# A change to a kernel

A Trainium2 kernel in raw Bass. Each change is traced through the code before it is run; then its result is given, and at the end why.

## The inputs

From the reference program:

~~~python
kernel_name = 'mk_gnn_preln_d2_gnn_r64_59b6d0'
~~~

The reference program's inputs, by name, type and shape:

~~~text
x: float32 [100000, 64]
src: int32 [50000]
dst: int32 [50000]
edge_attr_32: float32 [50000, 32]
L0_gnn_u: float32 [16, 1]
L0_gnn_W1: float32 [97, 128]
L0_gnn_b1: float32 [128]
L0_gnn_W2: float32 [128, 64]
L0_gnn_b2: float32 [64]
L1_gnn_W: float32 [64, 64]
L1_gnn_b: float32 [64]
~~~

## The kernel

This version passes the check below. Parts that the changes do not touch are left out, as marked.

~~~python
from contextlib import ExitStack
import concourse.bass as bass
from concourse import mybir
F32 = mybir.dt.float32
I32 = mybir.dt.int32
U32 = mybir.dt.uint32
BF16 = mybir.dt.bfloat16
F16 = mybir.dt.float16
ALU = mybir.AluOpType
ACT = mybir.ActivationFunctionType
AX = mybir.AxisListType
P = 128
N = 100000
E = 50000
FE = 32
D = 64
HID = 128
EPS = 1e-5
COLS = 512
POS = P * COLS
BT = 4
BLK = BT * P
BLOCKS = -(-E // BLK)
PAIRS = BLOCKS // 2
STEP = 1024
# ... lines 26 to 35 stand in the diff
PAD = GROUPS * UNIT
DUMMY = STEP
ROWS = BLOCKS * STEP + DUMMY
# ... lines 39 to 44 left out
XRING = 8
HRING = 2
# ... lines 47 to 57 stand in the diff
    T = nc.dram_tensor("node_table", [ROWS, D], F32).ap()
    rows_src = nc.dram_tensor("rows_src", [3, POS], F32).ap()
    rows_dst = nc.dram_tensor("rows_dst", [1, POS], F32).ap()
    recs = [nc.dram_tensor(f"records{s}", [(BLOCKS + 1) * BLK, REC], F32).ap() for s in range(2)]
    with ExitStack() as ctx:
        def sb(name, shape, dt=F32):
            return ctx.enter_context(nc.sbuf_tensor(name, shape, dt))
        def ps(name, shape):
            return ctx.enter_context(nc.psum_tensor(name, shape, F32))
        def sem(name):
            return ctx.enter_context(nc.semaphore(name))
        def several(name, k):
            return [sem(f"{name}_{b_}") for b_ in range(k)]
        def two(name):
            return several(name, 2)
        ident = sb("ident", [P, P])
        one = sb("one", [P, P])
        one_b = sb("one_b", [P, P], BF16)
# ... lines 76 to 80 left out
        prow_i = sb("prow_i", [P, P], I32)
        flip = sb("flip", [P, 7, P])
        psign_i = sb("psign_i", [P, 1], I32)
# ... lines 84 to 92 stand in the diff
        limit_i = sb("limit_i", [1, GROUPS], I32)
        limit = sb("limit", [1, GROUPS])
# ... lines 95 to 99 left out
        w2_s = sb("w2_s", [P, D])
        b2_bc = sb("b2_bc", [P, D])
        w_s = sb("w_s", [D, 2 * D])
        b_bc = sb("b_bc", [P, D])
        wb_s = sb("wb_s", [D + 1, D])
        wd = sb("wd", [P, 2, D])
# ... lines 106 to 113 stand in the diff
        c_bc = sb("c_bc", [P, D])
        relub = sb("relub", [P, D])
        node_i = sb("node_i", [P, COLS], I32)
# ... lines 117 to 129 left out
        side_in = sb("side_in", [P, 2])
        row_f = sb("row_f", [1, P])
# ... lines 132 to 139 stand in the diff
        gi = [sb(f"gi{s}", [P, COLS], I32) for s in range(2)]
        share = sb("share", [P, COLS])
        sx = sb("sx", [P, COLS], I32)
# ... lines 143 to 145 left out
        bound = sb("bound", [P, SPAN])
        bound_u = sb("bound_u", [P, SPAN])
# ... lines 148 to 154 stand in the diff
        start_row = [sb(f"start_row{s}", [1, GROUPS], I32) for s in range(2)]
        start_f = sb("start_f", [1, GROUPS])
# ... lines 157 to 160 left out
        source_i = sb("source_i", [P, BT], I32)
        stage_i = sb("stage_i", [P, BT], I32)
        c_rows = [sb(f"c_rows{b_}", [96, 2 * BLK]) for b_ in range(2)]
# ... lines 164 to 174 stand in the diff
        mv = [sb(f"mv{b_}", [P, BT, 2]) for b_ in range(2)]
        sd = [sb(f"sd{b_}", [P, BT]) for b_ in range(2)]
        rstd = [sb(f"rstd{b_}", [P, BT]) for b_ in range(2)]
        nmr = [sb(f"nmr{b_}", [P, BT]) for b_ in range(2)]
# ... lines 179 to 185 stand in the diff
        p_m = [ps(f"p_m{b_}", [P, BLK]) for b_ in range(2)]
# ... lines 187 to 194 stand in the diff
        s_v = sem("vector_step")
        s_src = sem("src_loaded")
# ... lines 197 to 207 left out
        s_base = sem("starts_summed")
# ... lines 209 to 223 left out
        pool_blocks = sem("pool_blocks")
        pe_blocks = sem("pe_blocks")
# ... lines 226 to 237 stand in the diff
        d_in = [two(f"dense_in{s}") for s in range(2)]
        d_out = [several(f"dense_out{s}", ORING) for s in range(2)]
        stat_ok, var_ok, sd_ok, rstd_ok = sem("stat_ok"), sem("var_ok"), sem("sd_ok"), sem("rstd_ok")
        norm_ok, h_ok, ht_ok, hts_ok = sem("norm_ok"), sem("h_ok"), sem("ht_ok"), sem("hts_ok")
        g_dense_in, g_dense_ok, g_dense_out = two("g_dense_in"), two("g_dense_ok"), two("g_dense_out")
        g_row_in, g_row_ok, g_sent = two("g_row_in"), two("g_row_ok"), two("g_sent")
# ... lines 244 to 250 stand in the diff
        for k in range(10, 17):
            turn_from.append(moves % 2)
# ... lines 253 to 257 left out
        block = ctx.enter_context(nc.Block())
        def as_row(c):
# ... lines 260 to 274 stand in the diff
                return at.rearrange("(b p t) d -> p b (t d)", b=2, p=P)
            return at.rearrange("(s p) d -> p s d", p=P)
        def looped_rows(table, m):
            return table[bass.ds(STEP * m, STEP), :].rearrange("(q p t) d -> p q (t d)", p=P, t=2)
        def buf_rows(tile, b_=0):
            return tile[:, b_, :].rearrange("p (q r) -> p q r", q=4)
        def pair_rows(tile, side):
            if side == 0:
# ... lines 283 to 289 stand in the diff
            sp.wait_ge(s_pad, 1)
            full = HALF_E // COLS
# ... lines 292 to 296 left out
            for to, of in ((0, 0), (1, 2), (2, 1)):
                sp.dma_start(w1_s[FE * to:FE * (to + 1), :], W1[FE * of:FE * (of + 1), :]).then_inc(s_w, 16)
# ... lines 299 to 301 left out
            sp.dma_start(w2_s[:, :], W2).then_inc(s_w, 16)
# ... lines 303 to 305 left out
            sp.dma_start(b_bc[:, :], b.partition_broadcast(P)).then_inc(s_w, 16)
# ... lines 307 to 315 left out
            for s in range(2):
                sp.dma_start(recs[s][BLOCKS * BLK:, :].rearrange("(p t) r -> p (t r)", t=BT), pad_rec[:, 0:BT * REC]).then_inc(s_tail, 16)
            for t in (T, out):
                sp.dma_start(t[BLOCKS * STEP:ROWS, :].rearrange("(p c) d -> p (c d)", p=P), pad_rec[:, :]).then_inc(s_tail, 16)
# ... lines 320 to 326 left out
            def windows(side, m):
                g = BLOCKS * side + m
                starts = start_row[side][0:1, PER * m:PER * (m + 1) if side == 0 else PER * m + PER // 2]
                _, at = nc.values_load_multi_w_load_instructions(starts, engines=[mybir.EngineType.SP], min_val=0, max_val=E,
# ... lines 331 to 353 left out
            for k in range(2):
                for r in range(3):
                    sp.dma_start(c_rows[k][FE * r:FE * (r + 1), :],
                                 rows_src[r, 2 * BLK * k:2 * BLK * (k + 1)].partition_broadcast(FE)).then_inc(rows_in[k], 16)
            for n in range(BLOCKS + SRC_PUT + 2):
                if n == SRC_WIN:
                    sp.wait_ge(s_preset, WRING)
# ... lines 361 to 368 left out
            for b_ in range(ORING):
                sp.wait_ge(d_out[0][b_], 16 * ((PAIRS - 1 - b_) // ORING + 1))
            sp.sem_inc(table_ok, 1)
            sp.wait_ge(s_fast, 1)
            with sp.If(sp.value_load(fast[0:1, 0:1], min_val=0, max_val=1)):
# ... lines 374 to 380 left out
                for b_ in range(ORING):
                    sp.wait_ge(d_out[1][b_], 16 * ((PAIRS - 1 - b_) // ORING + 1))
            with sp.Else():
                def dense(side, table, to):
                    def step(n):
# ... lines 386 to 392 left out
                        sp.dma_start(looped_rows(to, n), buf_rows(dout[0])).then_inc(g_dense_out[side], 16)
                        sp.wait_ge(g_dense_out[side], 16 * (n + 1))
                        sp.sem_inc(sp_steps, 1)
                    with nc.sync.Fori(0, BLOCKS - 1) as n:
                        step(n)
# ... lines 398 to 408 stand in the diff
                    sp.wait_ge(rec_out[slot], 16 * ((BLOCKS - 1 - slot) // RRING + 1))
# ... lines 410 to 422 left out
                with nc.sync.Fori(0, BLOCKS) as n:
                    sp.dma_start(c_rows[0][0:D, 0:BLK], rows_dst[0, bass.ds(BLK * n, BLK)].partition_broadcast(D)).then_inc(g_c, 16)
                    sp.wait_ge(g_rec, n + 1)
                    sp.dma_start(recs[1][bass.ds(BLK * n, BLK), 0:D].rearrange("(p t) d -> p t d", t=BT), whole[:, :, :]).then_inc(g_stored, 16)
# ... lines 427 to 430 left out
        def _(pool):
            g = nc.gpsimd
            step = [0]
            def link(ins):
                step[0] += 1
                ins.then_inc(s_pool, 1)
                pool.wait_ge(s_pool, step[0])
# ... lines 438 to 440 left out
            for m in range(7):
                g.iota(flip[:, m, :].bitcast(I32), [[2 ** (6 - m), P]], base=64, channel_multiplier=0).then_inc(s_flip, 1)
            pool.wait_ge(s_flip, 7)
            link(g.memset(dn_i[:, :], PAD))
            g.memset(ds_i[:, :], 0).then_inc(s_dpad, 1)
# ... lines 446 to 475 left out
            g.tensor_copy(ds_f[:, :], ds_i[:, :]).then_inc(s_dplane, 1)
# ... lines 477 to 480 left out
            pool.wait_ge(s_signs, SPAN)
            link(g.tensor_scalar(less[:, 1:SPAN + 1], signs[:, :], 0.5, COLS / 2, ALU.mult, ALU.add))
            g.tensor_tensor(in_group[:, :], less[:, 1:SPAN + 1], less[:, 0:SPAN], ALU.subtract).then_inc(s_above, 1)
# ... lines 484 to 489 left out
            link(g.tensor_tensor(over[:, 0:LAST], start_f[:, 1:LAST + 1], start_f[:, 0:LAST], ALU.subtract))
# ... lines 491 to 504 stand in the diff
                    pool.wait_ge(turned, n - XRING + 1)
                for t in range(BT):
                    g.indirect_dma_start(
                        out=xa[n % XRING][:, t, 0:FE], out_offset=None, in_=edge_attr,
                        in_offset=bass.IndirectOffsetOnAxis(ap=gi[0][:, BT * n + t:BT * n + t + 1], axis=0)).then_inc(gathered[n % XRING], 16)
            def gather_x(n):
                k = BLOCKS + n
                if n < XRING:
                    pool.wait_ge(turned, k - XRING + 1)
                else:
                    pool.wait_ge(h_ok, n - XRING + 1)
                for t in range(BT):
                    g.indirect_dma_start(
                        out=xa[k % XRING][:, t, :], out_offset=None, in_=T,
                        in_offset=bass.IndirectOffsetOnAxis(ap=gi[1][:, BT * n + t:BT * n + t + 1], axis=0)).then_inc(gathered[k % XRING], 16)
# ... lines 520 to 525 stand in the diff
                pool.wait_ge(table_ok, 1)
                for n in range(BLOCKS):
                    gather_x(n)
            with pool.Else():
                def scatter(side, table):
                    with g.Fori(0, BLOCKS) as n:
                        pool.wait_ge(g_row_ok[side], n + 1)
                        pool.sem_inc(pool_blocks, 1)
                        for t in range(BT):
                            g.indirect_dma_start(
                                out=table, out_offset=bass.IndirectOffsetOnAxis(ap=stage_i[:, t:t + 1], axis=0),
                                in_=whole[:, t, :], in_offset=None, compute_op=ALU.add).then_inc(g_sent[side], 16)
                    pool.wait_ge(g_sent[side], 16 * BT * BLOCKS)
                scatter(0, T)
                with g.Fori(0, BLOCKS) as n:
                    pool.wait_ge(g_edge, n + 1)
                    pool.sem_inc(pool_blocks, 1)
                    for t in range(BT):
                        g.indirect_dma_start(
                            out=source_i[:, t:t + 1], out_offset=None, in_=src.rearrange("(e a) -> e a", a=1),
                            in_offset=bass.IndirectOffsetOnAxis(ap=stage_i[:, t:t + 1], axis=0)).then_inc(g_source, 16)
                    pool.wait_ge(g_source, 16 * BT * (n + 1))
                    pool.sem_inc(pool_blocks, 1)
                    for t in range(BT):
                        g.indirect_dma_start(
                            out=xa[0][:, t, :], out_offset=None, in_=T,
                            in_offset=bass.IndirectOffsetOnAxis(ap=source_i[:, t:t + 1], axis=0)).then_inc(g_x, 16)
                scatter(1, out)
        @block.scalar
        def _(act):
# ... lines 556 to 572 left out
            act.wait_ge(s_base, 1)
# ... lines 574 to 577 left out
            def scale_attr(n):
                act.wait_ge(gathered[n % XRING], 16 * BT * (n // XRING + 1))
# ... lines 580 to 583 left out
            def upper_windows(m):
                g = BLOCKS + m
                starts = start_row[1][0:1, PER * m + PER // 2:PER * (m + 1)]
                _, at = nc.values_load_multi_w_load_instructions(starts, engines=[mybir.EngineType.Activation], min_val=0, max_val=E,
                                                                 skip_runtime_bounds_check_because="each start is a count of rows, lowered to its limit on the chip")
                for n in range(AHEAD + 1) if m == 0 else [min(m + AHEAD, BLOCKS - 1)]:
                    stored = BLOCKS + n
                    act.wait_ge(rec_out[stored % RRING], 16 * (stored // RRING + 1))
                act.wait_ge(expanded, g - WRING + 1)
                for q in range(PER // 2):
                    s.dma_start(win[g % WRING][0:WP, PER // 2 + q, :], recs[1][bass.ds(at[q], WP), :]).then_inc(win_in[g % WRING], 16)
            def load_rows(k):
                act.wait_ge(feats_ok, 2 * k - 2)
                for r in range(3):
                    s.dma_start(c_rows[k % 2][FE * r:FE * (r + 1), :],
                                rows_src[r, 2 * BLK * k:2 * BLK * (k + 1)].partition_broadcast(FE)).then_inc(rows_in[k % 2], 16)
            def hidden(n):
                act.wait_ge(z_ok, n + 1)
                if n >= 2:
# ... lines 603 to 622 stand in the diff
            act.wait_ge(s_pt[0], 15)
# ... lines 624 to 635 left out
            for n in range(BLOCKS + SRC_REC):
# ... lines 637 to 642 left out
                if n == 3:
                    act.wait_ge(s_base, 2)
                    for h, row in enumerate(p_s[0]):
# ... lines 646 to 655 stand in the diff
                s.activation(sd[n % 2][:, :], mv[n % 2][:, :, 1], ACT.Sqrt, bias=eps_t[:, :]).then_inc(sd_ok, 1)
# ... lines 657 to 665 left out
            def take_turned(n):
# ... lines 667 to 669 left out
                s.copy(agg[n % 2][:, :], p_g[n % 2][:, 0:2 * P]).then_inc(hts_ok, 1)
            act.wait_ge(s_fast, 1)
            with act.If(act.value_load(fast[0:1, 0:1], min_val=0, max_val=1)):
                for n in range(BLOCKS + DST_WIN):
                    if valid(n - 1):
                        normalize(n - 1)
                    if valid(n):
# ... lines 677 to 687 stand in the diff
            with act.Else():
# ... lines 689 to 697 left out
        def _(dve):
            step = [0]
            v = nc.vector
            def link(ins):
                step[0] += 1
                ins.then_inc(s_v, 1)
                dve.wait_ge(s_v, step[0])
# ... lines 705 to 715 left out
            def row_of_empty():
                dve.wait_ge(s_w, 192)
                link(v.scalar_tensor_tensor(bias_z[:, :], w1u[:, :], u_s[:, 0:1], b1_s[:, :], ALU.mult, ALU.add))
                v.tensor_scalar(r0[:, :], bias_z[:, :].to_broadcast([P, P]), 0.0, None, ALU.max).then_inc(s_r0, 1)
# ... lines 720 to 732 left out
            def three_parts(row, at):
                link(v.tensor_copy(part_b[0][:, :], row[:, :]))
                link(v.tensor_tensor(part_f[0][:, :], row[:, :], part_b[0][:, :], ALU.subtract))
                link(v.tensor_copy(part_b[1][:, :], part_f[0][:, :]))
                link(v.tensor_tensor(part_f[1][:, :], part_f[0][:, :], part_b[1][:, :], ALU.subtract))
                link(v.tensor_scalar(part_f[1][:, :], part_f[1][:, :], ident[:, at + 2:at + 3], None, ALU.mult))
                link(v.scalar_tensor_tensor(part_f[2][:, :], part_b[1][:, :], ident[:, at + 1:at + 2], part_f[1][:, :], ALU.mult, ALU.add))
                link(v.scalar_tensor_tensor(part_f[1][:, :], part_b[0][:, :], ident[:, at + 0:at + 1], part_f[2][:, :], ALU.mult, ALU.add))
# ... lines 741 to 754 stand in the diff
                link(v.tensor_copy(low_node[:, :], low_node_i[:, 0:1]))
                link(v.tensor_scalar(bound_u[:, :], span_f[:, :], low_node[:, 0:1], None, ALU.add))
                v.tensor_scalar(bound[:, :], bound_u[:, :], float(UNIT), UNIT / 2 - 0.5, ALU.mult, ALU.add).then_inc(s_bound, 1)
            def rows_above():
                for k in range(SPAN):
                    v.tensor_scalar(above[:, k, :], group_of[:, :], bound_u[:, k:k + 1], None, ALU.is_gt)
                dve.wait_ge(s_signs, SPAN * 2)
                link(v.tensor_scalar(less[:, 1:SPAN + 1], signs[:, :], 0.5, COLS / 2, ALU.mult, ALU.add))
                v.tensor_tensor(in_group[:, :], less[:, 1:SPAN + 1], less[:, 0:SPAN], ALU.subtract).then_inc(s_above, 1)
# ... lines 764 to 771 left out
            def beside_turn(t):
# ... lines 773 to 788 left out
                elif t == 7:
                    weights_turned()
# ... lines 791 to 799 stand in the diff
                    dve.wait_ge(s_rows1, 1)
                    v.reduce_sum(wrong[0:1, 1:2], over[:, 0:LAST], AX.X)
# ... lines 802 to 820 left out
            def sort(to_turn, turned_by, beside=lambda t: None):
# ... lines 822 to 839 left out
                def exchange_halves(d, of=None, half_of=None, last=False, turned_next=False):
# ... lines 841 to 848 left out
                    first, _ = pairs(first_b, d)
                    apart, _ = pairs(apart_b, d)
# ... lines 851 to 907 left out
            def prepare(side, ka, kb):
# ... lines 909 to 925 left out
                if side == 0:
# ... lines 927 to 932 left out
                    v.tensor_scalar(hb[:, :], ha[:, :], -1.0, 1.0, ALU.mult, ALU.add).then_inc(s_row, 1)
# ... lines 934 to 952 left out
            def scans(n):
# ... lines 954 to 961 left out
                first = carry[:, 0:1] if n == 0 else feats[(n - 1) % 2][:, BLK - 1:BLK]
                v.tensor_tensor_scan(f[0:64, :], c[0:64, at:at + BLK], p_g[n % 2][0:64, :], first[0:64],
# ... lines 964 to 1006 stand in the diff
                if b_ == 0:
# ... lines 1008 to 1010 left out
                to = p_e[side][m % len(p_e[side])]
                if side == 0:
                    ins = v.tensor_tensor(dout[pair_ % ORING][:, b_, :], to[:, :], din[pair_ % 2][:, b_, :], ALU.add)
# ... lines 1014 to 1019 stand in the diff
                if valid(n - SRC_ADD):
# ... lines 1021 to 1032 stand in the diff
                    group_starts()
                    v.reduce_sum(wrong1[:, :], wrong[:, :], AX.X).then_inc(s_wrong, 1)
                if n == 5:
                    dve.wait_ge(s_wsum, 1)
                    v.tensor_scalar(fast[:, :], p_u[0:1, COLS - 1:COLS], 0.0, None, ALU.is_equal).then_inc(s_fast, 1)
# ... lines 1038 to 1040 left out
            with dve.If(dve.value_load(fast[0:1, 0:1], min_val=0, max_val=1)):
                def moments(n):
                    k = BLOCKS + n
                    dve.wait_ge(gathered[k % XRING], 16 * BT * (k // XRING + 1))
# ... lines 1045 to 1051 left out
                def norm(n):
# ... lines 1053 to 1057 left out
                    v.scalar_tensor_tensor(nmr[n % 2][:, :], mv[n % 2][:, :, 0], -1.0, rstd[n % 2][:, :],
                                           ALU.mult, ALU.mult).then_inc(norm_ok, 1)
                for n in range(BLOCKS + DST_ADD):
                    if valid(n):
# ... lines 1062 to 1073 stand in the diff
                        add_dense(1, n - DST_ADD)
            with dve.Else():
                step[0] = links
                dve.wait_ge(s_col, 2)
                def dense(side, row):
                    def step(n, parts=1):
                        dve.wait_ge(g_dense_in[side], 16 * (n + parts))
                        v.tensor_tensor(dout[0][:, 0, :].rearrange("p (q d) -> p q d", d=D),
                                        din[0][:, 0, :].rearrange("p (q d) -> p q d", d=D),
                                        row[:, :].unsqueeze(1).to_broadcast([P, 2 * BT, D]), ALU.add).then_inc(g_dense_ok[side], 1)
# ... lines 1084 to 1086 left out
                        step(n)
                    step(BLOCKS - 1, parts=2 if side == 0 else 1)
# ... lines 1089 to 1100 stand in the diff
                permute(sx, 3, 7)
                dense(0, c_bc)
# ... lines 1103 to 1113 left out
                with v.Fori(0, BLOCKS) as n:
                    v.tensor_copy(stage_i[:, :], gi[1][:, bass.ds(BT * n, BT)]).then_inc(g_edge, 1)
# ... lines 1116 to 1127 left out
                    v.scalar_tensor_tensor(nmr[0][:, :], mv[0][:, :, 0], -1.0, rstd[0][:, :], ALU.mult, ALU.mult).then_inc(g_norm, 1)
# ... lines 1129 to 1131 left out
                    v.tensor_tensor_scan(gagg[0:D, :], c_rows[0][0:D, 0:BLK], p_g[0][0:D, :], carry[0:D, 0:1],
                                         ALU.mult, ALU.add).then_inc(g_agg, 1)
                    dve.wait_ge(g_agg, n + 1)
                    v.tensor_copy(carry[0:D, :], gagg[0:D, BLK - 1:BLK]).then_inc(g_carry, 1)
                    dve.wait_ge(g_y, n + 1)
                    v.scalar_tensor_tensor(whole[:, :, :], p_m[0][:, 0:BT * D].rearrange("p (t d) -> p t d", d=D), 0.0,
                                           relub[:, :].unsqueeze(1).to_broadcast([P, BT, D]),
                                           ALU.max, ALU.subtract).then_inc(g_rec, 1)
# ... lines 1140 to 1145 left out
        def _(pe):
            mm = nc.tensor.matmul
# ... lines 1148 to 1174 left out
            turn_columns(p_z[1], dn_f).then_inc(s_dturn, 1)
            def between_turns(t):
                if t == 7:
                    sum_starts(1, 1)
                elif t == 5:
                    pe.wait_ge(s_r0, 1)
                    mm(p_g[0][:, 0:D], r0[:, :], w2_s[:, :], start=True, stop=True)
                    tr(p_g[1][:, 0:D], w_s[:, :], ident[0:D, 0:D]).then_inc(s_pw, 1)
            def index_turns(side):
# ... lines 1184 to 1187 left out
                mm(p_u[:, 259:260], shifted[:, 2:P + 2], side_out[:, 1:2], start=True, stop=True).then_inc(s_pt[side], 1)
# ... lines 1189 to 1191 left out
            tr(p_u[0:1, 0:P], rowmax[:, :], ident[:, :]).then_inc(s_pt[0], 1)
            pe.wait_ge(s_tt[0], 18)
            mm(p_u[:, 256:257], pmax[0:1, 0:P], one[0:1, 0:1], start=True, stop=True).then_inc(s_pt[0], 1)
# ... lines 1195 to 1212 left out
            def layer1(n):
                if n >= 2:
                    pe.wait_ge(hid_ok, n - 1)
                    keep_busy(p_z[n % 2])
                pe.wait_ge(feats_ok, n + 1)
# ... lines 1218 to 1228 stand in the diff
                ring = p_e[side]
                to = ring[m % len(ring)]
                if side == 1 or m >= 2:
                    pe.wait_ge(added, max(k - len(ring) + 1, BLOCKS * side))
                    if side == 0:
                        keep_busy(to)
# ... lines 1235 to 1252 stand in the diff
                if valid(n + 1):
                    turn_attr(n + 1)
                if n == 2:
                    sum_starts(0, 2)
                if n == 5:
                    pe.wait_ge(s_wrong, 1)
                    mm(p_u[0:1, COLS - 1:COLS], wrong1[:, 0:1], one[:, 0:1], start=True, stop=True).then_inc(s_wsum, 1)
# ... lines 1260 to 1266 left out
            with pe.If(pe.value_load(fast[0:1, 0:1], min_val=0, max_val=1)):
                def turn_h(n):
# ... lines 1269 to 1271 left out
                    for h in range(2):
                        last = tr(p_g[n % 2][:, P * h:P * (h + 1)], hn[n % 2][:, 2 * h:2 * h + 2, :].rearrange("p t d -> p (t d)"), ident[:, :])
                    last.then_inc(ht_ok, 1)
# ... lines 1275 to 1283 stand in the diff
                    if valid(n - DST_EXP):
                        expand(1, n - DST_EXP)
# ... lines 1286 to 1322 left out
~~~

## The check

Each version is built for the chip and then run in the instruction-level simulator with its race detector on. The run must end, and the outputs must be finite and agree with the reference within bounds. A version can fail by a data race, a semaphore race, a deadlock, NaN or inf, wrong values, a read of memory that it has not written, or a refusal by the build. The simulator fills memory that was never written with NaN and refuses most reads of bytes that still belong to an earlier tile.

## Change 1, to the kernel above

~~~diff
--- before.py
+++ after.py
@@ -26,10 +26,10 @@
 UNIT = 128
 PER = 8
 WP = 112
-CONST = (125, 122)
+CONST = (126, 127)
 AHEAD = 2
-REC = 98
-KEY = 96
+REC = 66
+KEY = 64
 GROUPS = 800
 SPAN = 12
 LAST = BLOCKS * PER
@@ -47,11 +47,12 @@
 RRING = 4
 WRING = 4
 ORING = 3
-SRC_REC, SRC_WIN, SRC_HOT, SRC_EXP, SRC_ADD, SRC_PUT = 2, 5, 7, 8, 9, 11
-DST_TAKE, DST_CONV, DST_UP, DST_REC, DST_WIN, DST_HOT, DST_EXP, DST_ADD, DST_PUT = 2, 3, 4, 5, 9, 11, 12, 13, 15
+SRC_REC, SRC_WIN, SRC_HOT, SRC_EXP, SRC_ADD, SRC_PUT = 1, 4, 6, 7, 8, 10
+DST_TAKE, DST_CONV, DST_REC, DST_WIN, DST_HOT, DST_EXP, DST_ADD, DST_PUT = 2, 3, 4, 8, 10, 11, 12, 14
 assert BLOCKS % 2 == 0 and N <= BLOCKS * STEP and PAD % STEP == 0
 assert HALF_E < 2 ** LOW and LOW_TOP < 255 * 256 and PAD + HIGH_ADD < 2 ** 17
 assert BT * REC <= DUMMY // P * D
+assert HRING * STEP <= SPAN * GROUPS // 2
 def valid(n):
     return 0 <= n < BLOCKS
 def build(nc, x, src, dst, edge_attr, u, W1, b1, W2, b2, W, b, out):
@@ -84,9 +85,9 @@
         psign = sb("psign", [P, 1])
         eps_t = sb("eps_t", [P, 1])
         shifted = sb("shifted", [P, P + 2])
-        node_i16 = sb("node_i16", [P, 2 * UNIT], I32)
         node_of = sb("node_of", [P, 2 * UNIT], BF16)
         base_i = sb("base_i", [P, GROUPS], I32)
+        node_i16 = base_i[:, 0:2 * UNIT]
         base_f = sb("base_f", [P, GROUPS])
         group_of = sb("group_of", [P, GROUPS], F16)
         span_f = sb("span_f", [P, SPAN])
@@ -106,8 +107,7 @@
         bias_z = sb("bias_z", [P, 1])
         r0 = sb("r0", [P, P])
         c_neg = sb("c_neg", [P, D])
-        c3 = [sb(f"c3_{s}", [P, D], BF16) for s in range(2)]
-        mask = [sb(f"mask{s}", [P, 1]) for s in range(2)]
+        added_rows = sb("added_rows", [P, D])
         nc3 = sb("nc3", [P, BT, D], BF16)
         part_b = [sb(f"part_b{q}", [P, D], BF16) for q in range(2)]
         part_f = [sb(f"part_f{q}", [P, D]) for q in range(3)]
@@ -132,8 +132,6 @@
         rowmax = sb("rowmax", [P, 1])
         pmax = sb("pmax", [1, P + 1])
         carry_p = sb("carry_p", [P, 1])
-        dn_i = sb("dn_i", [P, COLS], I32)
-        ds_i = sb("ds_i", [P, COLS], I32)
         dn_f = sb("dn_f", [P, COLS])
         ds_f = sb("ds_f", [P, COLS])
         pair = sb("pair", [P, 2], I32)
@@ -148,7 +146,9 @@
         signs = sb("signs", [P, SPAN])
         less = sb("less", [P, SPAN + 1])
         in_group = sb("in_group", [P, SPAN], F16)
-        above = sb("above", [P, SPAN, GROUPS], F16)
+        shared = sb("shared", [P, SPAN * GROUPS], F16)
+        above = shared[:, :].rearrange("p (k g) -> p k g", g=GROUPS)
+        shared_f = shared[:, :].bitcast(F32)
         sign_out = sb("sign_out", [P, COLS])
         over = sb("over", [1, GROUPS])
         over2 = sb("over2", [1, GROUPS])
@@ -164,11 +164,12 @@
         feats = [sb(f"feats{b_}", [96, BLK]) for b_ in range(2)]
         carry = sb("carry", [96, 1])
         hid = [sb(f"hid{b_}", [P, BLK]) for b_ in range(2)]
+        dn_i, ds_i = hid[0][:, :].bitcast(I32), hid[1][:, :].bitcast(I32)
         rec = [sb(f"rec{b_}", [P, BT, REC]) for b_ in range(RRING)]
         win = [sb(f"win{b_}", [P, 8, REC]) for b_ in range(WRING)]
-        rest = [sb(f"rest{b_}", [P, BT, D]) for b_ in range(2)]
-        rel = [sb(f"rel{b_}", [P, 8, 2], BF16) for b_ in range(2)]
-        oneh = [[sb(f"oneh{s}_{b_}", [P, *shape, UNIT], BF16) for b_ in range(HRING)] for s, shape in enumerate(((PER // 2, 3), (PER,)))]
+        rel = [sb(f"rel{b_}", [P, PER]) for b_ in range(2)]
+        hot0 = [sb(f"oneh{b_}", [P, PER // 2, 3, UNIT]) for b_ in range(HRING)]
+        hot1 = [shared_f[:, STEP * b_:STEP * (b_ + 1)].rearrange("p (s n) -> p s n", n=UNIT) for b_ in range(HRING)]
         din = [sb(f"din{b_}", [P, 2, BLK]) for b_ in range(2)]
         dout = [sb(f"dout{b_}", [P, 2, BLK]) for b_ in range(ORING)]
         stat = [sb(f"stat{b_}", [P, BT, 6]) for b_ in range(2)]
@@ -179,7 +180,6 @@
         hn = [sb(f"hn{b_}", [P, BT, D]) for b_ in range(2)]
         agg = [sb(f"agg{b_}", [P, 2 * P]) for b_ in range(2)]
         whole = sb("whole", [P, BT, D])
-        part = sb("part", [P, BT, D])
         gagg = sb("gagg", [D + 1, BLK])
         p_g = [ps(f"p_g{b_}", [P, BLK]) for b_ in range(2)]
         p_z = [ps(f"p_z{b_}", [P, BLK]) for b_ in range(2)]
@@ -187,8 +187,9 @@
         p_t = ps("p_t", [P, COLS])
         p_u = ps("p_u", [P, COLS])
         p_e = [[p_t, p_u], [p_t, p_u, p_z[1]]]
-        p_d = [p_m, [p_m[0], p_m[1], p_z[0]]]
+        p_d = [[p_m[0]], [p_m[0], p_z[0]]]
         p_s = [(p_t, p_u), p_m]
+        nodes = p_m[1][:, 0:2 * UNIT]
         s_w = sem("weights_loaded")
         s_const = sem("constants_made")
         s_pool = sem("pool_step")
@@ -226,12 +227,13 @@
         sp_steps = sem("sp_steps")
         s_r0 = sem("r0_ready")
         s_preset = sem("windows_preset")
+        s_preset1 = sem("dst_onehots_preset")
         s_start = sem("src_starts_ready")
         gathered = several("gathered", XRING)
         rows_in = two("rows_in")
         scaled, turned, scanned, feats_ok = sem("scaled"), sem("turned"), sem("scanned"), sem("feats_ok")
         z_ok, hid_ok, m_ok = sem("z_ok"), sem("hid_ok"), sem("m_ok")
-        upper_ok, rest_ok, middle_ok, lower_ok = sem("upper_ok"), sem("rest_ok"), sem("middle_ok"), sem("lower_ok")
+        copied = sem("records_copied")
         rec_out = several("rec_out", RRING)
         win_in = several("win_in", WRING)
         rel_ok, hot_ok, expanded, added = sem("rel_ok"), sem("hot_ok"), sem("expanded"), sem("added")
@@ -244,7 +246,6 @@
         g_pad, g_dst_in, g_rows_stored = sem("g_pad"), sem("g_dst_in"), sem("g_rows_stored")
         g_edge, g_source, g_x = sem("g_edge"), sem("g_source"), sem("g_x")
         g_stat, g_var, g_sd, g_rstd = sem("g_stat"), sem("g_var"), sem("g_sd"), sem("g_rstd")
-        g_part = sem("g_part")
         g_norm, g_h, g_ht, g_c = sem("g_norm"), sem("g_h"), sem("g_ht"), sem("g_c")
         g_agg, g_carry, g_y, g_rec, g_stored = sem("g_agg"), sem("g_carry"), sem("g_y"), sem("g_rec"), sem("g_stored")
         turn_from, moves = [], 9 * 10 // 2
@@ -260,15 +261,11 @@
             return c.rearrange("(a n) -> a n", a=1)
         def as_rows(c):
             return c.rearrange("(p j) -> p j", j=COLS)
-        def words(tile):
-            return tile[:, :, :].rearrange("p s w -> p (s w)").bitcast(BF16).rearrange("p (s w) -> p s w", w=2 * REC)
         def win_count(k):
             return sum(16 * PER // (2 if j < BLOCKS else 1) for j in range(k % WRING, k + 1, WRING))
         def delta(k):
             side, n = divmod(k, BLOCKS)
             return p_d[side][n % len(p_d[side])][:, 0:BT * D].rearrange("p (t d) -> p t d", d=D)
-        high_half = [t[:, :, :].rearrange("p t d -> p (t d)").bitcast(BF16).rearrange("p (t d w) -> p t d w", t=BT, w=2)[:, :, :, 1] for t in rest]
-        rec_words, win_words = [words(t) for t in rec], [words(t) for t in win]
         def rows_of(table, side, k):
             at = table[STEP * 2 * k:STEP * (2 * k + 2), :]
             if side == 0:
@@ -283,7 +280,7 @@
                 return tile[:, :, :]
             return tile[:, :, :].rearrange("p b (s d) -> p (b s) d", d=D)
         left = N - (BLOCKS - 1) * STEP - 512
-        def rec_rows(side, n, width=REC):
+        def rec_rows(side, n):
             return recs[side][BLK * n:BLK * (n + 1), :].rearrange("(p t) r -> p (t r)", t=BT)
         @block.sync
         def _(sp):
@@ -398,11 +395,7 @@
                     step(BLOCKS - 1)
                 def load_records(side):
                     with nc.sync.Fori(0, BLOCKS) as n:
-                        if side == 0:
-                            sp.dma_start(rec[0][:, :, :].rearrange("p t r -> p (t r)"),
-                                         recs[side][bass.ds(BLK * n, BLK), :].rearrange("(p t) r -> p (t r)", t=BT)).then_inc(g_row_in[side], 16)
-                        else:
-                            sp.dma_start(rec[0][:, :, 0:D], recs[side][bass.ds(BLK * n, BLK), 0:D].rearrange("(p t) d -> p t d", t=BT)).then_inc(g_row_in[side], 16)
+                        sp.dma_start(rec[0][:, :, 0:D], recs[side][bass.ds(BLK * n, BLK), 0:D].rearrange("(p t) d -> p t d", t=BT)).then_inc(g_row_in[side], 16)
                         sp.wait_ge(g_sent[side], 16 * BT * (n + 1))
                         sp.sem_inc(sp_steps, 1)
                 for slot in range(RRING):
@@ -491,14 +484,12 @@
             link(g.tensor_scalar(over[:, 0:LAST], over[:, 0:LAST], float(WP), None, ALU.is_gt))
             g.tensor_tensor(over[:, 0:LAST], over[:, 0:LAST], over2[:, 0:LAST], ALU.add).then_inc(s_rows1, 1)
             pool.wait_ge(s_wts, 1)
-            for t in oneh[0]:
+            for t in hot0:
                 link(g.memset(t[96:P, :, :, :], 0.0))
-                link(g.tensor_copy(t[96:P, :, 0:2, :], mask[0][96:P, 0:1].unsqueeze(2).unsqueeze(3).to_broadcast([P - 96, PER // 2, 2, UNIT])))
-            for t in oneh[1]:
-                link(g.tensor_copy(t[96:P, :, :], mask[1][96:P, 0:1].unsqueeze(2).to_broadcast([P - 96, PER, UNIT])))
-            for r, (t, w) in enumerate(zip(win, win_words)):
+                link(g.tensor_copy(t[96:P, :, 0:2, :], ident[96:P, CONST[0]:CONST[0] + 1].unsqueeze(2).unsqueeze(3).to_broadcast([P - 96, PER // 2, 2, UNIT])))
+            for r, t in enumerate(win):
                 link(g.memset(t[96:P, :, :], 0.0))
-                g.tensor_copy(w[96:P, :, 0:D], c3[1][96:P, :].unsqueeze(1).to_broadcast([P - 96, 8, D])).then_inc(s_preset, 1)
+                g.tensor_copy(t[96:P, :, 0:D], added_rows[96:P, :].unsqueeze(1).to_broadcast([P - 96, PER, D])).then_inc(s_preset, 1)
                 pool.wait_ge(s_preset, r + 1)
             def gather_attr(n):
                 if n >= XRING:
@@ -520,6 +511,12 @@
             pool.wait_ge(s_gi, 1)
             for n in range(BLOCKS):
                 gather_attr(n)
+            for b_ in range(XRING):
+                pool.wait_ge(gathered[b_], 16 * BT * len(range(b_, BLOCKS, XRING)))
+            pool.wait_ge(s_base, 2)
+            for r, t in enumerate(hot1):
+                g.tensor_copy(t[96:P, :, :], ident[96:P, CONST[1]:CONST[1] + 1].unsqueeze(2).to_broadcast([P - 96, PER, UNIT])).then_inc(s_preset1, 1)
+                pool.wait_ge(s_preset1, r + 1)
             pool.wait_ge(s_fast, 1)
             with pool.If(pool.value_load(fast[0:1, 0:1], min_val=0, max_val=1)):
                 pool.wait_ge(s_dcols, 1)
@@ -603,20 +600,16 @@
                     act.wait_ge(m_ok, n - 1)
                 s.activation(hid[n % 2][:, :].rearrange("p (t n) -> p n t", n=P), p_z[n % 2][:, :].rearrange("p (n t) -> p n t", t=BT),
                              ACT.Relu, bias=bias_z[:, :]).then_inc(hid_ok, 1)
-            def upper(k):
+            def record(side, n):
+                k = BLOCKS * side + n
                 act.wait_ge(m_ok, k + 1)
                 if k >= RRING:
                     act.wait_ge(rec_out[k % RRING], 16 * (k // RRING))
-                s.copy(rec_words[k % RRING][:, :, 0:D], delta(k)).then_inc(upper_ok, 1)
-            def middle(side, n):
-                k = BLOCKS * side + n
-                act.wait_ge(rest_ok, k + 1)
                 s.copy(rec[k % RRING][:, :, KEY], rn[side][:, BT * n:BT * (n + 1)])
-                s.copy(rec_words[k % RRING][:, :, D:2 * D], high_half[k % 2]).then_inc(middle_ok, 1)
+                s.copy(rec[k % RRING][:, :, 0:D], delta(k)).then_inc(copied, 1)
             def store_rec(side, n):
                 k = BLOCKS * side + n
-                act.wait_ge(middle_ok, k + 1)
-                act.wait_ge(lower_ok, k + 1)
+                act.wait_ge(copied, k + 1)
                 s.dma_start(rec_rows(side, n), rec[k % RRING][:, :, :].rearrange("p t r -> p (t r)")).then_inc(rec_out[k % RRING], 16)
             def from_columns(to, of):
                 return s.copy(to[:, :].rearrange("c (n t) -> c t n", t=BT), of[:, :].rearrange("c (t n) -> c t n", n=P))
@@ -646,10 +639,7 @@
                         last = s.copy(start_f[:, 400 * h:400 * (h + 1)], row[0:1, 0:400])
                     last.then_inc(s_near, 1)
                 if valid(n - SRC_REC):
-                    middle(0, n - SRC_REC)
-                if valid(n - 1):
-                    upper(n - 1)
-                if valid(n - SRC_REC):
+                    record(0, n - SRC_REC)
                     store_rec(0, n - SRC_REC)
             def deviation(n):
                 act.wait_ge(var_ok, n + 1)
@@ -677,11 +667,8 @@
                         deviation(n)
                     if valid(n - DST_TAKE):
                         take_turned(n - DST_TAKE)
-                    if valid(n - DST_UP):
-                        upper(BLOCKS + n - DST_UP)
                     if valid(n - DST_REC):
-                        middle(1, n - DST_REC)
-                    if valid(n - DST_REC):
+                        record(1, n - DST_REC)
                         store_rec(1, n - DST_REC)
                     if valid(n - DST_WIN):
                         upper_windows(n - DST_WIN)
@@ -741,14 +728,9 @@
             def constant_c():
                 three_parts(c_neg, 0)
                 link(v.tensor_copy(nc3[:, :, :], part_f[1][:, :].unsqueeze(1).to_broadcast([P, BT, D])))
-            def constant_b2():
-                three_parts(c_bc, CONST[0])
-                link(v.tensor_copy(c3[0][:, :], part_f[1][:, :]))
-            def constant_b():
-                three_parts(b_bc, CONST[1])
-                link(v.tensor_tensor(c3[1][:, :], part_f[1][:, :], c3[0][:, :], ALU.add))
-                for s in range(2):
-                    link(v.reduce_sum(mask[s][:, :], ident[:, CONST[s]:CONST[s] + 3], AX.X))
+            def constant_rows():
+                link(v.tensor_scalar(part_f[1][:, :], c_bc[:, :], ident[:, CONST[0]:CONST[0] + 1], None, ALU.mult))
+                link(v.scalar_tensor_tensor(added_rows[:, :], b_bc[:, :], ident[:, CONST[1]:CONST[1] + 1], part_f[1][:, :], ALU.mult, ALU.add))
                 v.tensor_copy(rowmax[:, :], eps_t[:, :]).then_inc(s_wts, 1)
             def bounds(first_node_i):
                 link(v.tensor_scalar(low_node_i[:, 0:1], first_node_i, 7, None, ALU.logical_shift_right))
@@ -791,9 +773,7 @@
                 elif t == 8:
                     constant_c()
                 elif t == 9:
-                    constant_b2()
-                elif t == 10:
-                    constant_b()
+                    constant_rows()
                 elif t == 11:
                     positions()
                 elif t == 13:
@@ -964,43 +944,34 @@
                                      ALU.mult, ALU.add)
                 v.tensor_tensor_scan(f[64:96, :], c[64:96, at:at + BLK], p_g[n % 2][0:32, :], first[64:96],
                                      ALU.min, ALU.max).then_inc(feats_ok, 1)
-            def remainder(k):
-                dve.wait_ge(upper_ok, k + 1)
-                if k >= 2:
-                    dve.wait_ge(middle_ok, k - 1)
-                v.tensor_tensor(rest[k % 2][:, :, :], delta(k), rec_words[k % RRING][:, :, 0:D], ALU.subtract).then_inc(rest_ok, 1)
-            def lower(k):
-                dve.wait_ge(rest_ok, k + 1)
-                v.tensor_tensor(rec_words[k % RRING][:, :, 2 * D:3 * D], rest[k % 2][:, :, :], high_half[k % 2], ALU.subtract).then_inc(lower_ok, 1)
             def relative(side, m):
                 k = BLOCKS * side + m
                 dve.wait_ge(win_in[k % WRING], win_count(k))
-                if side == 1:
-                    v.tensor_tensor(rel[k % 2][0:WP, :, :], win[k % WRING][0:WP, :, KEY].unsqueeze(2).to_broadcast([WP, PER, 2]),
-                                    base_f[0:WP, PER * m:PER * (m + 1)].unsqueeze(2).to_broadcast([WP, PER, 2]), ALU.subtract).then_inc(rel_ok, 1)
-                    return
-                v.tensor_tensor(rel[k % 2][0:WP, :, :].rearrange("p (q a) i -> p q a i", a=2),
-                                win[k % WRING][0:WP, :, KEY].rearrange("p (q a) -> p q a", a=2).unsqueeze(3).to_broadcast([WP, PER // 2, 2, 2]),
-                                base_f[0:WP, PER * m:PER * (m + 1):2].unsqueeze(2).unsqueeze(3).to_broadcast([WP, PER // 2, 2, 2]),
-                                ALU.subtract).then_inc(rel_ok, 1)
+                if side == 0:
+                    v.tensor_tensor(rel[k % 2][0:WP, :].rearrange("p (q a) -> p q a", a=2),
+                                    win[k % WRING][0:WP, :, KEY].rearrange("p (q a) -> p q a", a=2),
+                                    base_f[0:WP, PER * m:PER * (m + 1):2].unsqueeze(2).to_broadcast([WP, PER // 2, 2]),
+                                    ALU.subtract).then_inc(rel_ok, 1)
+                else:
+                    v.tensor_tensor(rel[k % 2][0:WP, :], win[k % WRING][0:WP, :, KEY], base_f[0:WP, PER * m:PER * (m + 1)],
+                                    ALU.subtract).then_inc(rel_ok, 1)
             def onehots(side, m):
                 k = BLOCKS * side + m
                 if m >= HRING:
                     dve.wait_ge(expanded, k - HRING + 1)
+                elif side == 1:
+                    dve.wait_ge(s_preset1, HRING)
                 dve.wait_ge(rel_ok, k + 1)
-                hot, near = oneh[side][m % HRING], rel[k % 2][0:WP, :, :].rearrange("p (q a) i -> p q a i", a=2)
-                nodes, loads = node_of[0:WP, :].rearrange("p (n i) -> p n i", i=2), PER // 2
+                near = rel[k % 2][0:WP, :]
                 if side == 1:
-                    v.tensor_tensor(hot[0:WP, :, :].rearrange("p s (n i) -> p s n i", i=2),
-                                    nodes[:, 0:UNIT // 2, :].unsqueeze(1).to_broadcast([WP, PER, UNIT // 2, 2]),
-                                    rel[k % 2][0:WP, :, :].unsqueeze(2).to_broadcast([WP, PER, UNIT // 2, 2]), ALU.is_equal).then_inc(hot_ok, 1)
+                    v.tensor_tensor(hot1[m % HRING][0:WP, :, :], nodes[0:WP, 0:UNIT].unsqueeze(1).to_broadcast([WP, PER, UNIT]),
+                                    near.unsqueeze(2).to_broadcast([WP, PER, UNIT]), ALU.is_equal).then_inc(hot_ok, 1)
                     return
-                v.tensor_tensor(hot[0:WP, :, 0:2, :].rearrange("p q s (n i) -> p q (s n) i", i=2),
-                                nodes.unsqueeze(1).to_broadcast([WP, loads, UNIT, 2]),
-                                near[:, :, 0, :].unsqueeze(2).to_broadcast([WP, loads, UNIT, 2]), ALU.is_equal)
-                v.tensor_tensor(hot[0:WP, :, 2, :].rearrange("p q (n i) -> p q n i", i=2),
-                                nodes[:, UNIT // 2:UNIT, :].unsqueeze(1).to_broadcast([WP, loads, UNIT // 2, 2]),
-                                near[:, :, 1, :].unsqueeze(2).to_broadcast([WP, loads, UNIT // 2, 2]), ALU.is_equal).then_inc(hot_ok, 1)
+                hot, near = hot0[m % HRING], near.rearrange("p (q a) -> p q a", a=2)
+                v.tensor_tensor(hot[0:WP, :, 0:2, :].rearrange("p q s n -> p q (s n)"), nodes[0:WP, :].unsqueeze(1).to_broadcast([WP, PER // 2, 2 * UNIT]),
+                                near[:, :, 0].unsqueeze(2).to_broadcast([WP, PER // 2, 2 * UNIT]), ALU.is_equal)
+                v.tensor_tensor(hot[0:WP, :, 2, :], nodes[0:WP, UNIT:2 * UNIT].unsqueeze(1).to_broadcast([WP, PER // 2, UNIT]),
+                                near[:, :, 1].unsqueeze(2).to_broadcast([WP, PER // 2, UNIT]), ALU.is_equal).then_inc(hot_ok, 1)
             def add_dense(side, m):
                 k, pair_, b_ = BLOCKS * side + m, m // 2, m % 2
                 dve.wait_ge(expanded, k + 1)
@@ -1014,6 +985,7 @@
                 else:
                     ins = v.scalar_tensor_tensor(dout[pair_ % ORING][:, b_, :], to[:, :], 0.0, din[pair_ % 2][:, b_, :], ALU.max, ALU.add)
                 ins.then_inc(added, 1)
+            link(v.tensor_copy(nodes, node_of[:, :]))
             for n in range(BLOCKS + SRC_ADD):
                 if valid(n):
                     scans(n)
@@ -1021,12 +993,7 @@
                     add_dense(0, n - SRC_ADD)
                 if valid(n - SRC_HOT):
                     relative(0, n - SRC_HOT)
-                if valid(n - SRC_REC):
-                    remainder(n - SRC_REC)
-                if valid(n - SRC_HOT):
                     onehots(0, n - SRC_HOT)
-                if valid(n - SRC_REC):
-                    lower(n - SRC_REC)
                 if n == 1:
                     rows_above()
                 if n == 3:
@@ -1062,12 +1029,8 @@
                         moments(n)
                     if valid(n - DST_HOT):
                         relative(1, n - DST_HOT)
-                    if valid(n - DST_REC):
-                        remainder(BLOCKS + n - DST_REC)
                     if valid(n):
                         norm(n)
-                    if valid(n - DST_REC):
-                        lower(BLOCKS + n - DST_REC)
                     if valid(n - DST_HOT):
                         onehots(1, n - DST_HOT)
                     if valid(n - DST_ADD):
@@ -1089,12 +1052,7 @@
                 def stage_rows(side):
                     with v.Fori(0, BLOCKS) as n:
                         dve.wait_ge(g_row_in[side], 16 * (n + 1))
-                        if side == 0:
-                            v.tensor_tensor(part[:, :, :], rec_words[0][:, :, 0:D], rec_words[0][:, :, D:2 * D], ALU.add).then_inc(g_part, 1)
-                            dve.wait_ge(g_part, n + 1)
-                            v.tensor_tensor(whole[:, :, :], part[:, :, :], rec_words[0][:, :, 2 * D:3 * D], ALU.add)
-                        else:
-                            v.tensor_copy(whole[:, :, :], rec[0][:, :, 0:D])
+                        v.tensor_copy(whole[:, :, :], rec[0][:, :, 0:D])
                         v.tensor_copy(stage_i[:, :], sx[:, bass.ds(BT * n, BT)]).then_inc(g_row_ok[side], 1)
                         dve.wait_ge(g_sent[side], 16 * BT * (n + 1))
                         v.tensor_copy(rowmax[:, :], eps_t[:, :])
@@ -1218,11 +1176,11 @@
                 mm(p_z[n % 2][:, :], w1_s[:, :], feats[n % 2][:, :], start=True, stop=True).then_inc(z_ok, 1)
             def layer2(n):
                 pe.wait_ge(hid_ok, n + 1)
-                if n >= 2:
-                    pe.wait_ge(rest_ok, n - 1)
-                mm(p_m[n % 2][:, 0:BT * D], one_b[0:3, :], nc3[0:3, :, :].rearrange("p q d -> p (q d)"), start=True, stop=False)
+                if n >= 1:
+                    pe.wait_ge(copied, n)
+                mm(p_m[0][:, 0:BT * D], one_b[0:3, :], nc3[0:3, :, :].rearrange("p q d -> p (q d)"), start=True, stop=False)
                 for t in range(BT):
-                    last = mm(p_m[n % 2][:, D * t:D * (t + 1)], hid[n % 2][:, P * t:P * (t + 1)], w2_s[:, :], start=False, stop=t == BT - 1)
+                    last = mm(p_m[0][:, D * t:D * (t + 1)], hid[n % 2][:, P * t:P * (t + 1)], w2_s[:, :], start=False, stop=t == BT - 1)
                 last.then_inc(m_ok, 1)
             def expand(side, m):
                 k = BLOCKS * side + m
@@ -1235,18 +1193,14 @@
                 pe.wait_ge(hot_ok, k + 1)
                 if side == 1:
                     for s in range(PER):
-                        for w in range(3):
-                            last = mm(to[:, D * s:D * (s + 1)], oneh[1][m % HRING][:, s, :], win_words[k % WRING][:, s, D * w:D * (w + 1)],
-                                      start=w == 0, stop=w == 2)
+                        last = mm(to[:, D * s:D * (s + 1)], hot1[m % HRING][:, s, :], win[k % WRING][:, s, 0:D], start=True, stop=True)
                     last.then_inc(expanded, 1)
                     return
                 for q in range(PER // 2):
                     for t, parts in enumerate((((0, 0),), ((1, 0), (2, 1)))):
                         for j, (s, a) in enumerate(parts):
-                            for w in range(3):
-                                last = mm(to[:, (2 * q + t) * D:(2 * q + t + 1) * D], oneh[side][m % HRING][:, q, s, :],
-                                          win_words[k % WRING][:, 2 * q + a, D * w:D * (w + 1)],
-                                          start=j == 0 and w == 0, stop=j == len(parts) - 1 and w == 2)
+                            last = mm(to[:, (2 * q + t) * D:(2 * q + t + 1) * D], hot0[m % HRING][:, q, s, :], win[k % WRING][:, 2 * q + a, 0:D],
+                                      start=j == 0, stop=j == len(parts) - 1)
                 last.then_inc(expanded, 1)
             turn_attr(0)
             for n in range(BLOCKS + SRC_EXP):
@@ -1275,9 +1229,9 @@
                 def conv(n):
                     k = BLOCKS + n
                     pe.wait_ge(hts_ok, n + 1)
-                    pe.wait_ge(rest_ok, max(k - 2, BLOCKS))
+                    pe.wait_ge(copied, max(k - 1, BLOCKS))
                     for h in range(2):
-                        last = mm(p_d[1][n % 3][:, P * h:P * (h + 1)], agg[n % 2][:, P * h:P * (h + 1)], wd[:, :, :].rearrange("p t d -> p (t d)"),
+                        last = mm(p_d[1][n % 2][:, P * h:P * (h + 1)], agg[n % 2][:, P * h:P * (h + 1)], wd[:, :, :].rearrange("p t d -> p (t d)"),
                                   start=True, stop=True)
                     last.then_inc(m_ok, 1)
                 for n in range(BLOCKS + DST_EXP):
~~~

### Trace

1. The hunks in order.
   - Constants: `CONST=(126,127)`, `REC=66`, `KEY=64`, every pipeline offset one lower, and `DST_UP` gone.
   - `node_i16` becomes `base_i[:, 0:256]`. `c3` and `mask` go, `added_rows` comes.
   - `dn_i`/`ds_i` become int32 views of `hid[0]`/`hid[1]`. `above` becomes a view of `shared`.
   - `rest`, `part` go; `rel` and `hot0` become fp32; `hot1` is an fp32 view of `shared`.
   - `p_d=[[p_m[0]],[p_m[0],p_z[0]]]`; `nodes` occupies `p_m[1]`.
   - Semaphores: `s_preset1` and `copied` replace `upper_ok`, `rest_ok`, `middle_ok`, `lower_ok`, `g_part`.
   - Pool: fp32 presets, and waits plus `hot1` presets after the attribute gathers.
   - ACT: one `record`. DVE: `constant_rows`, single-pass one-hots, the `nodes` copy. PE: one fp32 matmul where there were three bf16 ones.

2. Sizes. Bytes per partition: `hot0` is 2·4·3·128·4 = 12288 against 10240 for both old one-hot sets. `rec` falls 6272→4224, `win` 12544→8448, and `rest`, `part`, `dn_i`, `ds_i`, `node_i16` free about 8 KiB. SBUF use shrinks. `shared` holds 9600 F16 = 4800 fp32, and `hot1` needs 2048. `BT*REC`=264 ≤ 512. Eight PSUM tensors remain in eight banks.

3. Are the constant rows right? `added_rows` is `c_bc` times ident column 126 plus `b_bc` times column 127, so row 126 holds c, row 127 holds b, and all other rows are zero. `win[96:P, :, 0:D]` takes them. The window DMA overwrites rows 0..111 only, leaving 112..127. `hot0[..., 0:2, :]` is one on row 126 and load 2 is zero there, so output t=1 (loads 1 and 2) gets c once, and t=0 gets it once. `hot1` is one on row 127 only, giving b once. Rows 112..125 are zero in both operands, so no NaN enters the contraction.

4. Are the one-hot columns the same? The old `(n i)` grouping was linear: loads 0 and 1 took node_of 0..255, load 2 took 128..255. The new `nodes[0:WP, :]` over `(s n)` and `nodes[0:WP, UNIT:2*UNIT]` give the same. `near[:, :, 0]` serves the first two loads and `near[:, :, 1]` the third. Shapes are [112,4,256], [112,4,128] and [112,8,128]. Each instruction has one PSUM input, within the Trainium skill's limit in "PSUM — Partial Sum Buffer" of one PSUM tensor input per VectorE instruction.

5. `p_m[0]` for layer 2. For n=0 nothing was copied before. For n=1, `pe.wait_ge(copied, n)` needs 1, raised when `record(0,0)` has read the bank; for n=97 it needs 97. `record` waits `m_ok >= k+1`. ACT iteration n makes hidden(n-1), then record(n-1), which needs only layer2(n-1); the old `upper(n-1)` had the same wait at the same iteration. The chain has no cycle on the printed lines. The earlier key copy carries no increment, but it precedes the counted copy on strict-FIFO ACT, and the store waits for `copied`.

6. Side 1. BLOCKS is 98. conv(0) waits copied 98, so record(0,97) has left `p_m[0]`. conv(1) writes `p_z[0]` with the same wait; hidden(96), its last ACT reader, precedes record 97 on ACT. conv(2), k=100, waits 99, so record(1,0) is done with `p_m[0]`. conv(97), k=195, waits 194, covering conv(95)'s reader. `delta` uses n%2 likewise. `expand` uses `p_t`, `p_u`, `p_z[1]`, disjoint from these.

7. Record slots. Before any write `record` waits `rec_out` 16·(k//4): k=4 needs 16, k=195 needs 768. The windows still lag the records by three iterations on side 0 and four on side 1, and their `rec_out` waits are unchanged. Column 65 is not written by `record`, as column 97 was not before; its initialisation is in left-out lines, so it stays undecided.

8. `hot1` over `above`. Does PE still read `above` when Pool presets? `pool.wait_ge(s_base, 2)` follows `sum_starts(0, 2)`, the last printed consumer. The DVE's side-1 m=0 and m=1 wait `s_preset1 >= 2`; later m wait `expanded, k-1`. Rows 96..111 written by Pool and again by DVE are therefore ordered. Each gathered wait is 64 per block of that slot, 13 for slots 0 and 1 and 12 for the others, exactly what `gather_attr` issues, before any `gather_x`.

9. `nodes` in `p_m[1]`. Side 1's start sums use both `p_m` banks and ACT reads them. Could the DVE copy overtake that read? DVE waits `s_rows1`, which Pool raises after using `start_f`, in the `beside_turn` area before the main loop as far as it is printed. That closes this reader. Afterwards layer2 and conv leave `p_m[1]` alone and only DVE reads it; `link` waits for the copy. Which banks `index_turns` and ACT's `from_columns` use just before the loop is left out, so a late ACT reader of `p_m[1]` cannot be excluded.

10. `dn_i`/`ds_i` in `hid`. Pool converts `ds_i` before it raises `s_dplane`, which DVE waits for within its sort. hidden(0) needs `z_ok`, hence scans(0), which DVE issues after its sorts. Each view is 512 words, equal to COLS. `node_i16` in `base_i`: the iotas and conversions of both are left out, so their order is undecided.

11. Early transient users of `p_u`. The DVE reads column 511 at n=5; expand(0,1) reaches `p_u` only after `hot_ok` 2, made in DVE iteration 7. expand(0,0) into `p_t` follows the window, hence the starts ACT copied. The one-iteration shift leaves both ordered.

12. Matmul flags. In side 0 each 64-column group starts at j=0 and finishes before the next starts, so a later clear of bank bits hurts no open group. Side 1 has single matmuls. fp32 on both sides replaces the three-part split at no loss of accuracy visible in the code.

13. Fallback. Both sides load 64 columns; `whole` is a plain copy, ordered with `stage_i` on DVE before `g_row_ok`. Nothing printed reads `part` or `g_part` any longer. `constant_rows` still raises `s_wts` after linked writes, so Pool reads a finished `added_rows`.

14. Weighing. No printed line yields a fault. The riskiest new access is Pool's `hot1` preset over `above`, closed by `pool.wait_ge(s_base, 2)`. Among what remains open are the `node_i16` alias and the banks ACT reads before the loop; a failure there would most likely be a data race. The forecast is a pass.

Verdict before the run: it passes the check (chance of passing: 69 in 100).

### Result

The version passed the check. It also gave the right result on a Trainium2 chip.

## Why change 1 passed

A near version failed with a data race:

~~~text
PsumBankConflict: PSUM bank conflict (core 0): DVE READ(p_m0) and the earlier Activation READ(p_m0) both use PSUM bank 4, partitions 0-31, and nothing orders them: the earlier instruction is Activation instruction #91 and engine DVE is only synchronized with Activation instructions through #81.
Prior Instruction I-10461 : ACT TensorCopy out=[dt.float32@rec0_set:[[264, 128], [66, 4], [1, 64]]] in=[dt.float32@p_m0_set:[[512, 128], [1, 256]]]  update:S[records_copied]++1
[cut]
~~~

From that version to this one:

~~~diff
--- before.py
+++ after.py
@@ -188,7 +188,7 @@
         p_u = ps("p_u", [P, COLS])
         p_e = [[p_t, p_u], [p_t, p_u, p_z[1]]]
-        p_d = [p_m, [p_m[0], p_m[1], p_z[0]]]
+        p_d = [[p_m[0]], [p_m[0], p_z[0]]]
         p_s = [(p_t, p_u), p_m]
-        nodes = p_m[0][:, BT * D:BT * D + 2 * UNIT]
+        nodes = p_m[1][:, 0:2 * UNIT]
         s_w = sem("weights_loaded")
         s_const = sem("constants_made")
@@ -1177,9 +1177,9 @@
             def layer2(n):
                 pe.wait_ge(hid_ok, n + 1)
-                if n >= 2:
-                    pe.wait_ge(copied, n - 1)
-                mm(p_m[n % 2][:, 0:BT * D], one_b[0:3, :], nc3[0:3, :, :].rearrange("p q d -> p (q d)"), start=True, stop=False)
+                if n >= 1:
+                    pe.wait_ge(copied, n)
+                mm(p_m[0][:, 0:BT * D], one_b[0:3, :], nc3[0:3, :, :].rearrange("p q d -> p (q d)"), start=True, stop=False)
                 for t in range(BT):
-                    last = mm(p_m[n % 2][:, D * t:D * (t + 1)], hid[n % 2][:, P * t:P * (t + 1)], w2_s[:, :], start=False, stop=t == BT - 1)
+                    last = mm(p_m[0][:, D * t:D * (t + 1)], hid[n % 2][:, P * t:P * (t + 1)], w2_s[:, :], start=False, stop=t == BT - 1)
                 last.then_inc(m_ok, 1)
             def expand(side, m):
@@ -1230,7 +1230,7 @@
                     k = BLOCKS + n
                     pe.wait_ge(hts_ok, n + 1)
-                    pe.wait_ge(copied, max(k - 2, BLOCKS))
+                    pe.wait_ge(copied, max(k - 1, BLOCKS))
                     for h in range(2):
-                        last = mm(p_d[1][n % 3][:, P * h:P * (h + 1)], agg[n % 2][:, P * h:P * (h + 1)], wd[:, :, :].rearrange("p t d -> p (t d)"),
+                        last = mm(p_d[1][n % 2][:, P * h:P * (h + 1)], agg[n % 2][:, P * h:P * (h + 1)], wd[:, :, :].rearrange("p t d -> p (t d)"),
                                   start=True, stop=True)
                     last.then_inc(m_ok, 1)
~~~

The easiest place to break is `nodes`, now read from PSUM by every `onehots` on DVE while ACT's `record` copies `delta(k)` out of PSUM. No semaphore orders those two reads. The passing version keeps them in different banks. `nodes = p_m[1][:, 0:2 * UNIT]` has one bank, and `p_d = [[p_m[0]], [p_m[0], p_z[0]]]` keeps every record out of it. `layer2` and `conv` write only the `p_d` banks. The smaller ring is paid for by stronger waits: `pe.wait_ge(copied, n)` in `layer2`, and `max(k - 1, BLOCKS)` in `conv`.

The near version put `nodes` in columns 256 to 511 of `p_m[0]`, while records used columns 0 to 255. The message shows ACT's copy from `p_m0_set`, `[1, 256]`, against `DVE READ(p_m0)`, both in bank 4. The bytes are disjoint and both accesses are reads. The DVE instruction is not printed; it is likely the one-hot compare reading `nodes`. DVE was synchronized with ACT only through #81, and the copy is #91.

The rule comes from the Trainium skill's "PSUM — Partial Sum Buffer": two engines must not use one bank and quadrant at once, reads against reads included, whatever the columns. The message applies the same rule. The near version was not run on a chip; by that page such an overlap raises an error and can return wrong data.

The trace in hindsight. The forecast was right. Step 9 decided it: "layer2 and conv leave `p_m[1]` alone and only DVE reads it"; steps 5 and 6 close the reuse of `p_m[0]` and `p_z[0]`. This statement is false: step 1 says every pipeline offset went one lower, but `DST_TAKE` and `DST_CONV` stay at 2 and 3; no later step rests on it. Step 14 ranked the `hot1` preset above the bank split, the place where the near version broke. Steps 7 (column 65), 8 (what raises `s_base`), 9 (ACT readers of `p_m[1]` before the loop) and 10 (`node_i16`) rested on left-out lines. The simulator pass settles those doubts for the race detector and the written-memory check. The correct result on the chip is one observation, not a proof of the ordering.

To carry over. When a long-lived constant moves into PSUM and one engine reads it without waiting for another engine's reads, check that the other engine uses no column of that bank in the same partitions, since two reads of disjoint columns still conflict. When the result ring shrinks to free a bank, recount the waits that protect each reused bank.
